# A change to a kernel

A Trainium2 kernel in raw Bass for eight cores. Each change is traced through the code before it is run; then its result is given, and at the end why.

## The inputs

From the reference program:

~~~python
kernel_name = 'mk_prb_d1_jaxref_1024_d9d627'
~~~

The reference program's inputs, by name, type and shape, before any split over the cores:

~~~text
L0_attn_x: float32 [16, 2048, 1024]
L0_attn_Wqkv: float32 [1024, 3072]
L0_attn_bqkv: float32 [3072]
L0_attn_Wproj: float32 [1024, 1024]
L0_attn_bproj: float32 [1024]
L0_attn_mapping: int32 [4096]
L0_ffn_w_gate: float32 [2816, 1024]
L0_ffn_w_up: float32 [2816, 1024]
L0_ffn_w_down: float32 [1024, 2816]
~~~

## The kernel

This version passes the check below. Parts that the changes do not touch are left out, as marked.

~~~python
import numpy as np
import ml_dtypes
import concourse.bass as bass
import concourse.mybir as mybir
from concourse.bass_utils import run_bass_kernel_spmd
from concourse.bass_core_rust import IndirectOffsetOnAxis
from contextlib import ExitStack
F32 = mybir.dt.float32
# ... lines 9 to 14 stand in the diff
SEQ = 2048
D = 1024
NT = SEQ // 128
NSEQ = 2
H = 16
I3 = 3072
FI = 2816
NKC = D // 128
NIC = FI // 128
SCALE = 0.125
# ... lines 25 to 33 stand in the diff
        self.v = 0
    def inc(self, inst, n=1):
        inst.then_inc(self.h, n)
        self.v += n
        return self.v
def build_nc(stage=9):
    bsub = stage - 30 if 30 <= stage < 40 else 99
    nc = bass.Bass("TRN2", target_bir_lowering=False)
    xin = nc.dram_tensor("xin", [NSEQ * SEQ, D], F32, kind="ExternalInput").ap()
    Wqkv = nc.dram_tensor("Wqkv", [D, I3], F32, kind="ExternalInput").ap()
    bqkv = nc.dram_tensor("bqkv", [1, I3], F32, kind="ExternalInput").ap()
    Wproj = nc.dram_tensor("Wproj", [D, D], F32, kind="ExternalInput").ap()
    bproj = nc.dram_tensor("bproj", [1, D], F32, kind="ExternalInput").ap()
    mapping = nc.dram_tensor("mapping", [4096, 1], I32, kind="ExternalInput").ap()
    wg = nc.dram_tensor("wg", [FI, D], F32, kind="ExternalInput").ap()
    wu = nc.dram_tensor("wu", [FI, D], F32, kind="ExternalInput").ap()
    wd = nc.dram_tensor("wd", [D, FI], F32, kind="ExternalInput").ap()
    ident_in = nc.dram_tensor("ident_in", [128, 128], BF16, kind="ExternalInput").ap()
    ones_in = nc.dram_tensor("ones_in", [1, 128], BF16, kind="ExternalInput").ap()
    etop_in = nc.dram_tensor("etop_in", [1, 128], BF16, kind="ExternalInput").ap()
    ebot_in = nc.dram_tensor("ebot_in", [1, 128], BF16, kind="ExternalInput").ap()
    ssel_in = nc.dram_tensor("ssel_in", [128, 128], BF16, kind="ExternalInput").ap()
    out = nc.dram_tensor("out", [NSEQ * SEQ, D], F32, kind="ExternalOutput").ap()
    qkv_dram = nc.dram_tensor("qkv_dram", [SEQ, I3], BF16, kind="Internal").ap()
    partial_dram = nc.dram_tensor("partial_dram", [NSEQ * SEQ, D], F32, kind="Internal").ap()
    kidx_dram = nc.dram_tensor("kidx_dram", [SEQ, 1], I32, kind="Internal").ap()
    with ExitStack() as st:
        sb = lambda n, s, d: st.enter_context(nc.sbuf_tensor(n, s, d))
        psb = lambda n, s, d: st.enter_context(nc.psum_tensor(n, s, d))
        mksem = lambda n: Sem(st.enter_context(nc.semaphore(n)))
        ld = mksem("ld")
        lg = mksem("lg")
        sv = mksem("sv")
        ss = mksem("ss")
        stn = mksem("stn")
        sout = mksem("sout")
        sp = mksem("sp")
        sq = mksem("sq")
        ident = sb("ident", [128, 128], BF16)
        ones_bf = sb("ones_bf", [1, 128], BF16)
        etop = sb("etop", [1, 128], BF16)
        ebot = sb("ebot", [1, 128], BF16)
        ssel = sb("ssel", [128, 128], BF16)
        onescol = sb("onescol", [128, 1], BF16)
        qidx = sb("qidx", [128, 16], I32)
        kidx = sb("kidx", [128, 16], I32)
        rs_all = sb("rs_all", [128, NSEQ * NT], F32)
        nmr_all = sb("nmr_all", [128, NSEQ * NT], F32)
        p1 = ExitStack()
        p1sb = lambda n, s, d: p1.enter_context(nc.sbuf_tensor(n, s, d))
        p1ps = lambda n, s, d: p1.enter_context(nc.psum_tensor(n, s, d))
        uneg = p1sb("uneg", [128, 16], F32)
        maskU = p1sb("maskU", [128, 1024], BF16)
        sc0 = p1sb("sc0", [128, 1024], F32)
        sc1 = p1sb("sc1", [128, 1024], F32)
        sc2 = p1sb("sc2", [128, 1024], F32)
        sc3 = p1sb("sc3", [128, 1024], F32)
        sc4 = p1sb("sc4", [128, 1024], F32)
        stats = p1sb("stats", [128, 16], F32)
        sexp = p1sb("sexp", [128, 1024], BF16)
        attn_tm = p1sb("attn_tm", [128, 1024], BF16)
        r_sb = p1sb("r_sb", [128, 16], F32)
        psQ = p1ps("psQ", [128, 512], F32)
        psU = p1ps("psU", [128, 512], F32)
        psA = p1ps("psA", [128, 1024], F32)
        psB = p1ps("psB", [128, 1024], F32)
        psT = p1ps("psT", [128, 1024], BF16)
        psS = p1ps("psS", [128, 32], F32)
        g0 = ExitStack()
        g0sb = lambda n, s, d: g0.enter_context(nc.sbuf_tensor(n, s, d))
        map_col = g0sb("map_col", [128, 16], I32)
        map_colf = g0sb("map_colf", [128, 16], F32)
        u_col = g0sb("u_col", [128, 16], F32)
        u_colbf = g0sb("u_colbf", [128, 16], BF16)
        m64 = g0sb("m64", [32, 1], I32)
        m64f = g0sb("m64f", [32, 4], F32)
        m64i = g0sb("m64i", [32, 1], I32)
        mseg = g0sb("mseg", [32, 256], I32)
        msegf = g0sb("msegf", [32, 256], F32)
        kidx32 = g0sb("kidx32", [32, 64], F32)
# ... lines 114 to 119 left out
        with nc.Block() as blk:
# ... lines 121 to 137 left out
            def _(vec):
# ... lines 139 to 152 left out
                sv.inc(vec.tensor_single_scalar(m64f[:, 0:1], m64f[:, 0:1], 1.0 / 256.0, ALU.mult))
# ... lines 154 to 162 left out
                sv.inc(vec.tensor_single_scalar(m64f[:, 3:4], m64f[:, 3:4], 256.0, ALU.mult))
# ... lines 164 to 169 left out
                sv.inc(vec.tensor_scalar(map_rowf[:], map_rowf[:], -1.0, 8e9, ALU.add, ALU.mult))
# ... lines 171 to 209 left out
        with nc.Block() as blk:
# ... lines 211 to 216 left out
            def _(vec):
                vec.wait_ge(stn.h, stn.v)
                sv.inc(vec.tensor_copy(maskU[:, 0:512], psA[:, 0:512]))
                sv.inc(vec.tensor_scalar(uneg[:], psS[:, 0:16], -1.0, 1e10, ALU.add, ALU.mult))
# ... lines 221 to 235 left out
        with ExitStack() as g1:
# ... lines 237 to 239 left out
            Wproj_sb = g1sb("Wproj_sb", [128, NKC, D], BF16)
# ... lines 241 to 252 left out
            bproj_bf = g1sb("bproj_bf", [1, D], BF16)
# ... lines 254 to 265 left out
            for seq in range(NSEQ if stage >= 5 else (1 if (stage >= 2 or stage >= 30) else 0)):
                if True:
# ... lines 268 to 287 left out
                    with nc.Block() as blk:
                        @blk.sync
                        def _(sync):
                            for t in range(T):
# ... lines 292 to 295 left out
                                sync.dma_start(out=xbA[t % 2][:],
                                               in_=xin[seq * SEQ + 128 * t:seq * SEQ + 128 * t + 128, :]).then_inc(ld.h, 16)
                                ld.v += 16
                        @blk.vector
                        def _(vec):
                            for t in range(T):
# ... lines 302 to 310 left out
                                sv.inc(vec.reciprocal(stats[:, 15:16], stats[:, 14:15]))
                                vec.wait_ge(ss.h, rstdv(t))
                                sv.inc(vec.tensor_scalar(sc2[:], xbA[t % 2][:], stats[:, 12:13],
                                                         rs_all[:, NT * seq + t:NT * seq + t + 1],
                                                         ALU.subtract, ALU.mult))
# ... lines 316 to 319 left out
                                sv.inc(vec.scalar_tensor_tensor(nmr_all[:, NT * seq + t:NT * seq + t + 1],
                                                                stats[:, 12:13], -1.0,
                                                                rs_all[:, NT * seq + t:NT * seq + t + 1],
                                                                ALU.mult, ALU.mult))
                        @blk.scalar
                        def _(scal):
                            for t in range(T + 1):
                                assert ss.v == csa(t), (t, ss.v)
                                if t <= T - 1:
                                    scal.wait_ge(sv.h, cva(t) + 5)
                                    ss.inc(scal.activation(rs_all[:, NT * seq + t:NT * seq + t + 1],
                                                           stats[:, 15:16], AF.Sqrt))
                                if t >= 1:
                                    scal.wait_ge(stn.h, txnv(t - 1))
                                    ss.inc(scal.copy(xnTA[(t - 1) % 2][:], psT[:]))
                                    for oc in range(6):
                                        scal.wait_ge(stn.h, qkvchunk(t - 1, oc))
                                        if t >= 2 and oc == 0:
                                            scal.wait_ge(sp.h, spA + t - 1)
                                        pq = psQ if oc % 2 == 0 else psU
                                        ss.inc(scal.copy(qkvA[(t - 1) % 2][:, 512 * oc:512 * (oc + 1)],
# ... lines 341 to 378 left out
                if stage >= 3 or stage >= 30:
# ... lines 380 to 417 left out
                    with nc.Block() as blk:
# ... lines 419 to 520 left out
                        def _(scal):
                            for j in range(T + 2):
                                if j >= 2:
                                    jj = j - 2
                                    scal.wait_ge(stn.h, EV[("attnT", jj)])
                                    ss.inc(scal.copy(attn_fm[:, :, 128 * jj:128 * (jj + 1)],
                                                     psT[:].rearrange("p (c t) -> p c t", t=128)))
                                    assert ss.v == EV[("fmcopy", jj)]
                                if j <= T - 1:
                                    scal.wait_ge(stn.h, EV[("tq", j)])
                                    ss.inc(scal.copy(QselT[:], psT[:]))
                                    scal.wait_ge(stn.h, EV[("tk", j)])
                                    ss.inc(scal.copy(KselT[:], psT[:]))
                                    scal.wait_ge(sv.h, EV[("subm", j)])
                                    ss.inc(scal.activation(sxB[j % 2][:], sc4[:], AF.Exp, scale=SCALE))
# ... lines 536 to 538 left out
                        def _(vec):
                            for j in range(T + 2):
                                if j <= T - 1:
# ... lines 542 to 546 left out
                                    sv.inc(vec.tensor_tensor(
# ... lines 548 to 550 left out
                                        ALU.add))
                                    vec.wait_ge(sv.h, sv.v)
                                    sv.inc(vec.tensor_reduce(stats[:, 0:16],
                                                             sc3[:].rearrange("p (h q) -> p h q", q=64),
                                                             AX.X, ALU.max))
                                    vec.wait_ge(sv.h, sv.v)
                                    sv.inc(vec.scalar_tensor_tensor(
# ... lines 558 to 561 left out
                                        ALU.add, ALU.subtract))
                                    assert sv.v == EV[("subm", j)]
                                if 1 <= j <= T:
                                    jj = j - 1
                                    vec.wait_ge(stn.h, EV[("pv", jj)])
                                    sv.inc(vec.tensor_scalar_add(r_sb[:], psS[:, 16 * (jj % 2):16 * (jj % 2) + 16], 1e-6))
                                    vec.wait_ge(sv.h, sv.v)
                                    sv.inc(vec.reciprocal(r_sb[:], r_sb[:]))
                                    vec.wait_ge(sv.h, sv.v)
                                    at = atB[jj % 2]
                                    if jj >= 2:
                                        vec.wait_ge(stn.h, EV[("attnT", jj - 2)])
                                    sv.inc(vec.tensor_tensor(
                                        at[:, 0:512].rearrange("p (g d) -> p g d", d=64),
                                        psQ[:].rearrange("p (g d) -> p g d", d=64),
                                        r_sb[:, 0:8].rearrange("p h -> p h ()").broadcast_to((128, 8, 64)),
                                        ALU.mult))
                                    sv.inc(vec.tensor_tensor(
                                        at[:, 512:1024].rearrange("p (g d) -> p g d", d=64),
                                        psU[:].rearrange("p (g d) -> p g d", d=64),
                                        r_sb[:, 8:16].rearrange("p h -> p h ()").broadcast_to((128, 8, 64)),
                                        ALU.mult))
                                    assert sv.v == EV[("evacTT", jj)]
                            assert sv.v == EV["end_cv"]
                if stage >= 4:
                    T = NT
                    cbC = [sc0, sc1]
                    pbC = [sc2, sc3]
                    svC, stnC, ldC, lgC, spC = sv.v, stn.v, ld.v, lg.v, sp.v
                    projv = lambda t: stnC + 2 * (t + 1)
                    addsv_c = lambda t: svC + 2 * (t + 1)
                    ldcv = lambda t: ldC + 16 * (t + 1)
                    with nc.Block() as blk:
                        @blk.sync
                        def _(sync):
                            for t in range(T):
                                if t >= 1:
                                    sync.wait_ge(ld.h, ldcv(t - 1))
                                if t >= 2:
                                    sync.wait_ge(sv.h, addsv_c(t - 2))
                                sync.dma_start(out=cbC[t % 2][:],
                                               in_=xin[seq * SEQ + 128 * t:seq * SEQ + 128 * t + 128, :]).then_inc(ld.h, 16)
                                ld.v += 16
                        @blk.tensor
                        def _(tensor):
                            for t in range(T):
                                assert stn.v == stnC + 2 * t
                                if t >= 2:
                                    tensor.wait_ge(sv.h, addsv_c(t - 2))
                                banks = (psQ[:], psU[:]) if t % 2 == 0 else (psA[:, 0:512], psA[:, 512:1024])
                                for oc in range(2):
                                    for c in range(NKC):
                                        tensor.matmul(banks[oc], attn_fm[:, c, 128 * t:128 * (t + 1)],
                                                      Wproj_sb[:, c, 512 * oc:512 * (oc + 1)],
                                                      start=(c == 0), stop=False)
                                    stn.inc(tensor.matmul(banks[oc], ones_bf[0:1, :],
                                                          bproj_bf[0:1, 512 * oc:512 * (oc + 1)],
                                                          start=False, stop=True))
                        @blk.vector
                        def _(vec):
                            for t in range(T):
                                assert sv.v == svC + 2 * t
                                vec.wait_ge(stn.h, projv(t))
                                vec.wait_ge(ld.h, ldcv(t))
                                if t >= 2:
                                    vec.wait_ge(sp.h, spC + t - 1)
                                banks = (psQ[:], psU[:]) if t % 2 == 0 else (psA[:, 0:512], psA[:, 512:1024])
                                sv.inc(vec.tensor_add(pbC[t % 2][:, 0:512], banks[0], cbC[t % 2][:, 0:512]))
                                sv.inc(vec.tensor_add(pbC[t % 2][:, 512:1024], banks[1], cbC[t % 2][:, 512:1024]))
                        @blk.gpsimd
                        def _(gpsimd):
                            for t in range(1, T + 1):
                                gpsimd.wait_ge(sv.h, addsv_c(t - 1))
                                gpsimd.dma_start(
                                    out=partial_dram[seq * SEQ + 128 * (t - 1):seq * SEQ + 128 * t, :],
                                    in_=pbC[(t - 1) % 2][:]).then_inc(lg.h, 16)
                                lg.v += 16
                                gpsimd.wait_ge(lg.h, lg.v)
                                gpsimd.sem_inc(sp.h, 1)
                                sp.v += 1
        p1.close()
        with ExitStack() as g2:
            g2sb = lambda n, s, d: g2.enter_context(nc.sbuf_tensor(n, s, d))
            g2ps = lambda n, s, d: g2.enter_context(nc.psum_tensor(n, s, d))
# ... lines 646 to 663 stand in the diff
            xsc = g2sb("xsc", [128, 64], F32)
            psG = [g2ps(f"psG{i}", [128, 512], F32) for i in range(3)]
            psV = [g2ps(f"psV{i}", [128, 512], F32) for i in range(3)]
            psD = [g2ps(f"psD{i}", [128, 512], F32) for i in range(2)]
            blocks = lambda ap: ap.rearrange("p (g s) -> p g s", s=16)
            spread = lambda ap, nb: ap.rearrange("p g -> p g ()").broadcast_to((128, nb, 16))
            chunks = []
            for wsrc, wdst, nrow, ncol, cw in [(wg, wgqT, NIC, D, D), (wu, wuqT, NIC, D, D), (wd, wdqT, NKC, FI, HU)]:
                for r in range(nrow):
# ... lines 673 to 683 stand in the diff
                    for c in range(NCH + 2):
                        if c < NCH:
                            wsrc, wdst, r, c0, cw = chunks[c]
# ... lines 687 to 693 stand in the diff
                            wsrc, wdst, r, c0, cw = chunks[b]
                            sync.wait_ge(w_out.h, b + 1)
                            wtrans[b % 2].inc(sync.dma_start_transpose(
                                out=wdst[:, c0 // 128:(c0 + cw) // 128, 128 * r:128 * (r + 1)],
                                in_=wc[b % 2][:, 0:cw]), 16)
                    sync.wait_ge(wtrans[0].h, wtrans[0].v)
                    sync.wait_ge(wtrans[1].h, wtrans[1].v)
                @blk.scalar
                def _(scal):
                    for c in range(NCH):
# ... lines 704 to 712 stand in the diff
                        pre = c < NCH
                        post = c >= 1
                        b = c - 1
# ... lines 716 to 764 stand in the diff
            NU = 2 * NTT
            UCH = [(0, 512), (512, 512), (1024, 384)]
            xld = [mksem(f"xld{i}") for i in range(2)]
            pld = [mksem(f"pld{i}") for i in range(2)]
            ost = [mksem(f"ost{i}") for i in range(2)]
# ... lines 770 to 781 stand in the diff
                def _(sync):
                    for r in range(2):
                        pld[r].inc(sync.dma_start(out=pp[r][:], in_=partial_dram[128 * r:128 * (r + 1), :]), 16)
                    for s in range(-5, NU + 5):
                        if s % 2 == 1:
# ... lines 787 to 794 stand in the diff
                                ost[r % 2].inc(sync.dma_start(out=out[128 * r:128 * (r + 1), :], in_=pp[r % 2][:]), 16)
                        else:
                            r = (s - 6) // 2 + 2
                            if 2 <= r < NTT:
                                sync.wait_ge(ost[r % 2].h, 16 * (r // 2))
                                pld[r % 2].inc(sync.dma_start(out=pp[r % 2][:],
                                                              in_=partial_dram[128 * r:128 * (r + 1), :]), 16)
                        u = s - 2
                        if 0 <= u < NU:
                            sync.wait_ge(h_out.h, u + 1)
                            if u >= 3:
                                sync.wait_ge(down_u.h, u - 2)
                            hqt[u % 3].inc(sync.dma_start_transpose(out=hqT[u % 3][:], in_=wc[u % 2][:]), 16)
                        if s % 2 == 0:
                            t = (s + 2) // 2
                            if 0 <= t < NTT:
                                sync.wait_ge(x_out.h, t + 1)
                                if t >= 2:
                                    sync.wait_ge(up_done.h, 6 * (t - 1))
                                xqt[t % 2].inc(sync.dma_start_transpose(out=xqT[t % 2][:], in_=xc[t % 2][:]), 16)
                    sync.wait_ge(ost[0].h, 16 * (NTT // 2))
                    sync.wait_ge(ost[1].h, 16 * (NTT // 2))
                @blk.tensor
                def _(tensor):
                    for s in range(NU + 3):
                        if s < NU:
                            t, half = s // 2, s % 2
                            if half == 0:
                                tensor.wait_ge(xqt[t % 2].h, 16 * (t // 2 + 1))
                            for c, (i0, iw) in enumerate(UCH):
                                g = 3 * s + c
                                if g >= 3:
                                    tensor.wait_ge(silu_ev.h, g - 2)
                                m = None
                                for k in range(NKC):
                                    m = tensor.matmul(psG[g % 3][:, 0:iw], xqT[t % 2][:, k, :],
                                                      wgqT[:, k, HU * half + i0:HU * half + i0 + iw],
                                                      start=(k == 0), stop=(k == NKC - 1))
                                gate_done.inc(m)
                                if g >= 3:
                                    tensor.wait_ge(copy_ev.h, g - 2)
                                for k in range(NKC):
                                    m = tensor.matmul(psV[g % 3][:, 0:iw], xqT[t % 2][:, k, :],
                                                      wuqT[:, k, HU * half + i0:HU * half + i0 + iw],
                                                      start=(k == 0), stop=(k == NKC - 1))
                                up_done.inc(m)
                        u = s - 3
                        if u >= 0:
                            r, half = u // 2, u % 2
                            tensor.wait_ge(hqt[u % 3].h, 16 * (u // 3 + 1))
                            if half == 0 and r >= 1:
                                tensor.wait_ge(resid.h, 2 * r)
                            m = None
                            for oc in range(2):
                                for k in range(HB):
                                    m = tensor.matmul(psD[oc][:], hqT[u % 3][:, k, :],
                                                      wdqT[:, HB * half + k, 512 * oc:512 * (oc + 1)],
                                                      start=(half == 0 and k == 0), stop=(half == 1 and k == HB - 1))
                            down_u.inc(m)
                @blk.scalar
# ... lines 855 to 881 stand in the diff
                                copy_ev.inc(scal.copy(su[s % 2][:, i0:i0 + iw], psV[g % 3][:, 0:iw]))
                        if s % 2 == 0:
# ... lines 884 to 890 stand in the diff
                    for s in range(-3, NU + 4):
                        r = (s - 5) // 2
                        if s % 2 == 1 and 0 <= r < NTT:
                            vec.wait_ge(down_u.h, 2 * (r + 1))
                            vec.wait_ge(pld[r % 2].h, 16 * (r // 2 + 1))
                            for oc in range(2):
                                resid.inc(vec.tensor_add(pp[r % 2][:, 512 * oc:512 * (oc + 1)], psD[oc][:],
# ... lines 898 to 913 stand in the diff
                        b = s - 2
# ... lines 915 to 968 stand in the diff
                            vec.wait_ge(x_e.h, t + 1)
                            x_m.inc(vec.tensor_scalar(xmg[:], xmg[:], 1.0, 96.0, ALU.max, ALU.mult))
                            vec.wait_ge(x_m.h, t + 1)
                            x_w.inc(vec.tensor_tensor(w, w, xmg[:], ALU.add))
# ... lines 973 to 979 stand in the diff
    s = np.zeros((128, 128), dtype=ml_dtypes.bfloat16)
    s[0, 0:64] = 1.0
    s[64, 64:128] = 1.0
    return s
def kernel(L0_attn_x, L0_attn_Wqkv, L0_attn_bqkv, L0_attn_Wproj, L0_attn_bproj,
           L0_attn_mapping, L0_ffn_w_gate, L0_ffn_w_up, L0_ffn_w_down):
    x = np.ascontiguousarray(np.asarray(L0_attn_x, dtype=np.float32).reshape(16 * SEQ, D))
    consts = dict(
        Wqkv=np.ascontiguousarray(np.asarray(L0_attn_Wqkv, np.float32)),
        bqkv=np.ascontiguousarray(np.asarray(L0_attn_bqkv, np.float32).reshape(1, I3)),
        Wproj=np.ascontiguousarray(np.asarray(L0_attn_Wproj, np.float32)),
        bproj=np.ascontiguousarray(np.asarray(L0_attn_bproj, np.float32).reshape(1, D)),
        mapping=np.ascontiguousarray(np.asarray(L0_attn_mapping, np.int32).reshape(4096, 1)),
        wg=np.ascontiguousarray(np.asarray(L0_ffn_w_gate, np.float32)),
        wu=np.ascontiguousarray(np.asarray(L0_ffn_w_up, np.float32)),
        wd=np.ascontiguousarray(np.asarray(L0_ffn_w_down, np.float32)),
        ident_in=np.eye(128, dtype=ml_dtypes.bfloat16),
        ones_in=np.ones((1, 128), dtype=ml_dtypes.bfloat16),
        etop_in=np.concatenate([np.ones((1, 64)), np.zeros((1, 64))], axis=1).astype(ml_dtypes.bfloat16),
        ebot_in=np.concatenate([np.zeros((1, 64)), np.ones((1, 64))], axis=1).astype(ml_dtypes.bfloat16),
        ssel_in=_ssel(),
    )
    nc = build_nc()
    in_maps = []
    for c in range(8):
        m = dict(consts)
        m["xin"] = np.ascontiguousarray(x[c * NSEQ * SEQ:(c + 1) * NSEQ * SEQ, :])
        in_maps.append(m)
    res = run_bass_kernel_spmd(nc, in_maps, core_ids=list(range(8)))
    outs = [np.asarray(res.results[c]["out"]) for c in range(8)]
    return np.concatenate(outs, axis=0).reshape(16, SEQ, D)
~~~

## The check

Each version is built for the chip and then run in the instruction-level simulator with its race detector on. The run must end, and the outputs must be finite and agree with the reference within bounds. A version can fail by a data race, a semaphore race, a deadlock, NaN or inf, wrong values, a read of memory that it has not written, or a refusal by the build. The simulator fills memory that was never written with NaN and refuses most reads of bytes that still belong to an earlier tile.

## Change 1, to the kernel above

~~~diff
--- before.py
+++ after.py
@@ -9,6 +9,7 @@
 BF16 = mybir.dt.bfloat16
 I32 = mybir.dt.int32
 U16 = mybir.dt.uint16
+I16 = mybir.dt.int16
 AF = mybir.ActivationFunctionType
 ALU = mybir.AluOpType
 AX = mybir.AxisListType
@@ -25,9 +26,7 @@
 HU = FI // 2
 HB = HU // 128
 NB = HU // 16
-CELL = 1.5 * 2.0 ** 21
-HALF = 0.125
-SHRINK = 1.0 + 2.0 ** -21
+QSCALE = 4.0 * (1.0 - 2.0 ** -22)
 class Sem:
     def __init__(self, handle):
         self.h = handle
@@ -646,18 +645,21 @@
             wgqT = g2sb("wgqT", [128, NKC, FI], BF16)
             wuqT = g2sb("wuqT", [128, NKC, FI], BF16)
             wdqT = g2sb("wdqT", [128, NIC, D], BF16)
-            sg = [g2sb(f"sg{i}", [128, HU], F32) for i in range(3)]
+            sg = [g2sb(f"sg{i}", [128, HU], F32) for i in range(2)]
             su = [g2sb(f"su{i}", [128, HU], F32) for i in range(2)]
             wc = [g2sb(f"wc{i}", [128, HU], BF16) for i in range(2)]
+            ki = [g2sb(f"ki{i}", [128, HU], I16) for i in range(2)]
+            xki = g2sb("xki", [128, D], I16)
             mg = g2sb("mg", [128, HU], BF16)
             hqT = [g2sb(f"hqT{i}", [128, HB, 128], BF16) for i in range(3)]
-            xb = [g2sb(f"xb{i}", [128, D], F32) for i in range(2)]
+            xb01 = g2sb("xb01", [128, 2 * D], F32)
+            xb = [xb01[:, 0:D], xb01[:, D:2 * D]]
             xc = [g2sb(f"xc{i}", [128, D], BF16) for i in range(2)]
             xmg = g2sb("xmg", [128, D], BF16)
             xqT = [g2sb(f"xqT{i}", [128, NKC, 128], BF16) for i in range(2)]
             pp = [g2sb(f"pp{i}", [128, D], F32) for i in range(2)]
-            am = g2sb("am", [128, NB], F32)
-            rs = g2sb("rs", [128, NB], F32)
+            am = [g2sb(f"am{i}", [128, NB], F32) for i in range(2)]
+            rs = [g2sb(f"rs{i}", [128, NB], F32) for i in range(2)]
             sc = [g2sb(f"hsc{i}", [128, NB], F32) for i in range(2)]
             xam = g2sb("xam", [128, 64], F32)
             xrs = g2sb("xrs", [128, 64], F32)
@@ -673,11 +675,12 @@
                     for c0 in range(0, ncol, cw):
                         chunks.append((wsrc, wdst, r, c0, cw))
             NCH = len(chunks)
+            wrow = [sg[0], sg[1], xb01]
             wload = [mksem(f"wload{i}") for i in range(3)]
             wtrans = [mksem(f"wtrans{i}") for i in range(2)]
-            w_am, w_rs, w_sc, w_rc, w_v = [mksem("w_" + n) for n in ("am", "rs", "sc", "rc", "v")]
-            w_ya, w_yb = mksem("w_ya"), mksem("w_yb")
-            w_vh, w_e, w_m, w_w, w_q, w_out = [mksem("w_" + n) for n in ("vh", "e", "m", "w", "q", "out")]
+            w_am, w_sc, w_rc, w_v = [mksem("w_" + n) for n in ("am", "sc", "rc", "v")]
+            w_k, w_vh = mksem("w_k"), mksem("w_vh")
+            w_e, w_m, w_w, w_q, w_out = [mksem("w_" + n) for n in ("e", "m", "w", "q", "out")]
             with nc.Block() as blk:
                 @blk.sync
                 def _(sync):
@@ -687,7 +690,7 @@
                             if c >= 3:
                                 sync.wait_ge(w_v.h, c - 2)
                             wload[c % 3].inc(sync.dma_start(
-                                out=sg[c % 3][:, 0:cw],
+                                out=wrow[c % 3][:, 0:cw],
                                 in_=wsrc[128 * r:128 * (r + 1), c0:c0 + cw]), 16)
                         if c >= 2:
                             b = c - 2
@@ -704,9 +707,12 @@
                         cw = chunks[c][4]
                         v = su[c % 2][:, 0:cw]
                         scal.wait_ge(w_v.h, c + 1)
-                        w_ya.inc(scal.activation(v, v, AF.Copy, bias=-HALF))
-                        scal.wait_ge(w_ya.h, c + 1)
-                        w_yb.inc(scal.activation(v, v, AF.Copy, bias=CELL))
+                        w_k.inc(scal.activation(ki[c % 2][:, 0:cw], v, AF.Copy, scale=QSCALE, bias=-0.5))
+                        scal.wait_ge(w_k.h, c + 1)
+                        if c >= 2:
+                            scal.wait_ge(wtrans[c % 2].h, 16 * (c // 2))
+                        w_vh.inc(scal.activation(wc[c % 2][:, 0:cw], ki[c % 2][:, 0:cw], AF.Copy,
+                                                 scale=0.25, bias=0.125))
                 @blk.vector
                 def _(vec):
                     for c in range(NCH + 1):
@@ -716,49 +722,41 @@
                         if pre:
                             cw = chunks[c][4]
                             nb = cw // 16
-                            wrow = sg[c % 3][:, 0:cw]
+                            wr = wrow[c % 3][:, 0:cw]
                             v = su[c % 2][:, 0:cw]
                         if post:
                             pw = chunks[b][4]
                             pb = pw // 16
-                            y = su[b % 2][:, 0:pw]
                             w = wc[b % 2][:, 0:pw]
                             m = mg[:, 0:pw]
                         if pre:
                             vec.wait_ge(wload[c % 3].h, 16 * (c // 3 + 1))
-                            w_am.inc(vec.tensor_reduce(am[:, 0:nb], blocks(wrow), AX.X, ALU.max,
+                            w_am.inc(vec.tensor_reduce(am[c % 2][:, 0:nb], blocks(wr), AX.X, ALU.max,
                                                        apply_absolute_value=True))
-                        if post:
-                            vec.wait_ge(w_yb.h, b + 1)
-                            if b >= 2:
-                                vec.wait_ge(wtrans[b % 2].h, 16 * (b // 2))
-                            w_vh.inc(vec.tensor_scalar(w, y, CELL, HALF, ALU.subtract, ALU.add))
-                        if pre:
-                            vec.wait_ge(w_am.h, c + 1)
-                            w_rs.inc(vec.tensor_scalar(rs[:, 0:nb], am[:, 0:nb], SHRINK / 6.0, SHRINK * 1e-12,
-                                                       ALU.mult, ALU.max))
-                            w_sc.inc(vec.tensor_scalar(sc[c % 2][:, 0:nb], am[:, 0:nb], 1.0 / 6.0, 1e-12,
-                                                       ALU.mult, ALU.max))
                         if post:
                             vec.wait_ge(w_vh.h, b + 1)
                             w_e.inc(vec.tensor_single_scalar(m.bitcast(U16), w.bitcast(U16), 0x7F80,
                                                              ALU.bitwise_and))
                         if pre:
-                            vec.wait_ge(w_rs.h, c + 1)
-                            w_rc.inc(vec.reciprocal(rs[:, 0:nb], rs[:, 0:nb]))
+                            vec.wait_ge(w_am.h, c + 1)
+                            w_sc.inc(vec.tensor_scalar(sc[c % 2][:, 0:nb], am[c % 2][:, 0:nb], 1.0 / 6.0, 1e-12,
+                                                       ALU.mult, ALU.max))
                         if post:
                             vec.wait_ge(w_e.h, b + 1)
                             w_m.inc(vec.tensor_scalar(m, m, 1.0, 96.0, ALU.max, ALU.mult))
                         if pre:
-                            vec.wait_ge(w_rc.h, c + 1)
-                            w_v.inc(vec.tensor_tensor(blocks(v), blocks(wrow), spread(rs[:, 0:nb], nb), ALU.mult))
+                            vec.wait_ge(w_sc.h, c + 1)
+                            w_rc.inc(vec.reciprocal(rs[c % 2][:, 0:nb], sc[c % 2][:, 0:nb]))
                         if post:
                             vec.wait_ge(w_m.h, b + 1)
                             w_w.inc(vec.tensor_tensor(w, w, m, ALU.add))
+                        if pre:
+                            vec.wait_ge(w_rc.h, c + 1)
+                            w_v.inc(vec.tensor_tensor(blocks(v), blocks(wr), spread(rs[c % 2][:, 0:nb], nb), ALU.mult))
+                        if post:
                             vec.wait_ge(w_w.h, b + 1)
                             w_q.inc(vec.tensor_tensor(w, w, m, ALU.subtract))
                             vec.wait_ge(w_q.h, b + 1)
-                            vec.wait_ge(w_sc.h, b + 1)
                             w_out.inc(vec.tensor_tensor(blocks(w), blocks(w), spread(sc[b % 2][:, 0:pb], pb),
                                                         ALU.mult))
             NTT = NSEQ * NT
@@ -770,12 +768,12 @@
             xqt = [mksem(f"xqt{i}") for i in range(2)]
             hqt = [mksem(f"hqt{i}") for i in range(3)]
             gate_done, up_done, down_u = mksem("gate_done"), mksem("up_done"), mksem("down_u")
-            silu_ev, copy_ev, h_ya, h_yb = mksem("silu_ev"), mksem("copy_ev"), mksem("h_ya"), mksem("h_yb")
-            x_n, x_ya, x_yb = mksem("x_n"), mksem("x_ya"), mksem("x_yb")
-            h_mul, h_am, h_rs, h_sc, h_rc, h_v = [mksem("h_" + n) for n in ("mul", "am", "rs", "sc", "rc", "v")]
-            h_vh, h_e, h_m, h_w, h_q, h_out = [mksem("h_" + n) for n in ("vh", "e", "m", "w", "q", "out")]
-            x_am, x_rs, x_sc, x_rc, x_v = [mksem("x_" + n) for n in ("am", "rs", "sc", "rc", "v")]
-            x_vh, x_e, x_m, x_w, x_q, x_out = [mksem("x_" + n) for n in ("vh", "e", "m", "w", "q", "out")]
+            silu_ev, copy_ev, h_k, h_vh = mksem("silu_ev"), mksem("copy_ev"), mksem("h_k"), mksem("h_vh")
+            x_n, x_k, x_vh = mksem("x_n"), mksem("x_k"), mksem("x_vh")
+            h_mul, h_am, h_sc, h_rc, h_v = [mksem("h_" + n) for n in ("mul", "am", "sc", "rc", "v")]
+            h_e, h_m, h_w, h_q, h_out = [mksem("h_" + n) for n in ("e", "m", "w", "q", "out")]
+            x_am, x_sc, x_rc, x_v = [mksem("x_" + n) for n in ("am", "sc", "rc", "v")]
+            x_e, x_m, x_w, x_q, x_out = [mksem("x_" + n) for n in ("e", "m", "w", "q", "out")]
             resid = mksem("resid")
             with nc.Block() as blk:
                 @blk.sync
@@ -787,8 +785,8 @@
                             t = (s + 5) // 2
                             if t < NTT:
                                 if t >= 2:
-                                    sync.wait_ge(x_vh.h, t - 1)
-                                xld[t % 2].inc(sync.dma_start(out=xb[t % 2][:], in_=xin[128 * t:128 * (t + 1), :]), 16)
+                                    sync.wait_ge(x_k.h, t - 1)
+                                xld[t % 2].inc(sync.dma_start(out=xb[t % 2], in_=xin[128 * t:128 * (t + 1), :]), 16)
                             r = (s - 5) // 2
                             if 0 <= r < NTT:
                                 sync.wait_ge(resid.h, 2 * (r + 1))
@@ -855,27 +853,30 @@
                 def _(scal):
                     for s in range(-4, NU + 2):
                         u = s - 2
-                        if 0 <= u < NU:
-                            v = sg[u % 3][:]
+                        t = (s + 2) // 2
+                        hq_now = 0 <= u < NU
+                        xq_now = s % 2 == 0 and 0 <= t < NTT
+                        if hq_now:
                             scal.wait_ge(h_v.h, u + 1)
-                            h_ya.inc(scal.activation(v, v, AF.Copy, bias=-HALF))
-                            scal.wait_ge(h_ya.h, u + 1)
-                            h_yb.inc(scal.activation(v, v, AF.Copy, bias=CELL))
-                        if s % 2 == 0:
-                            t = (s + 2) // 2
-                            if 0 <= t < NTT:
-                                v = xb[t % 2][:]
-                                scal.wait_ge(x_v.h, t + 1)
-                                x_ya.inc(scal.activation(v, v, AF.Copy, bias=-HALF))
-                                scal.wait_ge(x_ya.h, t + 1)
-                                x_yb.inc(scal.activation(v, v, AF.Copy, bias=CELL))
+                            h_k.inc(scal.activation(ki[u % 2][:], sg[u % 2][:], AF.Copy, scale=QSCALE, bias=-0.5))
+                        if xq_now:
+                            scal.wait_ge(x_v.h, t + 1)
+                            x_k.inc(scal.activation(xki[:], xb[t % 2], AF.Copy, scale=QSCALE, bias=-0.5))
+                        if hq_now:
+                            scal.wait_ge(h_k.h, u + 1)
+                            if u >= 2:
+                                scal.wait_ge(hqt[(u - 2) % 3].h, 16 * ((u - 2) // 3 + 1))
+                            h_vh.inc(scal.activation(wc[u % 2][:], ki[u % 2][:], AF.Copy, scale=0.25, bias=0.125))
+                        if xq_now:
+                            scal.wait_ge(x_k.h, t + 1)
+                            if t >= 2:
+                                scal.wait_ge(xqt[t % 2].h, 16 * (t // 2))
+                            x_vh.inc(scal.activation(xc[t % 2][:], xki[:], AF.Copy, scale=0.25, bias=0.125))
                         if 0 <= s < NU:
                             for c, (i0, iw) in enumerate(UCH):
                                 g = 3 * s + c
                                 scal.wait_ge(gate_done.h, g + 1)
-                                if c == 0 and s >= 3:
-                                    scal.wait_ge(h_vh.h, s - 2)
-                                silu_ev.inc(scal.activation(sg[s % 3][:, i0:i0 + iw], psG[g % 3][:, 0:iw], AF.Silu))
+                                silu_ev.inc(scal.activation(sg[s % 2][:, i0:i0 + iw], psG[g % 3][:, 0:iw], AF.Silu))
                                 scal.wait_ge(up_done.h, g + 1)
                                 if c == 0 and s >= 2:
                                     scal.wait_ge(h_mul.h, s - 1)
@@ -884,7 +885,7 @@
                             t = (s + 4) // 2
                             if t < NTT:
                                 scal.wait_ge(xld[t % 2].h, 16 * (t // 2 + 1))
-                                x_n.inc(scal.activation(xb[t % 2][:], xb[t % 2][:], AF.Identity,
+                                x_n.inc(scal.activation(xb[t % 2], xb[t % 2], AF.Identity,
                                                         bias=nmr_all[:, t:t + 1], scale=rs_all[:, t:t + 1]))
                 @blk.vector
                 def _(vec):
@@ -898,16 +899,14 @@
                                                          pp[r % 2][:, 512 * oc:512 * (oc + 1)]))
                         t = (s + 3) // 2
                         if s % 2 == 1 and t < NTT:
-                            xv = xb[t % 2][:]
+                            xv = xb[t % 2]
                             vec.wait_ge(x_n.h, t + 1)
                             x_am.inc(vec.tensor_reduce(xam[:], blocks(xv), AX.X, ALU.max,
                                                        apply_absolute_value=True))
                             vec.wait_ge(x_am.h, t + 1)
-                            x_rs.inc(vec.tensor_scalar(xrs[:], xam[:], SHRINK / 6.0, SHRINK * 1e-12,
-                                                       ALU.mult, ALU.max))
                             x_sc.inc(vec.tensor_scalar(xsc[:], xam[:], 1.0 / 6.0, 1e-12, ALU.mult, ALU.max))
-                            vec.wait_ge(x_rs.h, t + 1)
-                            x_rc.inc(vec.reciprocal(xrs[:], xrs[:]))
+                            vec.wait_ge(x_sc.h, t + 1)
+                            x_rc.inc(vec.reciprocal(xrs[:], xsc[:]))
                             vec.wait_ge(x_rc.h, t + 1)
                             x_v.inc(vec.tensor_tensor(blocks(xv), blocks(xv), spread(xrs[:], 64), ALU.mult))
                         u = s - 1
@@ -915,54 +914,42 @@
                         pre = 0 <= u < NU
                         post = 0 <= b < NU
                         if pre:
-                            h = sg[u % 3][:]
+                            h = sg[u % 2][:]
                             vec.wait_ge(silu_ev.h, 3 * (u + 1))
                             vec.wait_ge(copy_ev.h, 3 * (u + 1))
                             h_mul.inc(vec.tensor_mul(h, h, su[u % 2][:]))
                         if post:
-                            y = sg[b % 3][:]
                             w = wc[b % 2][:]
-                            vec.wait_ge(h_yb.h, b + 1)
-                            if b >= 2:
-                                vec.wait_ge(hqt[(b - 2) % 3].h, 16 * ((b - 2) // 3 + 1))
-                            h_vh.inc(vec.tensor_scalar(w, y, CELL, HALF, ALU.subtract, ALU.add))
                         if pre:
                             vec.wait_ge(h_mul.h, u + 1)
-                            h_am.inc(vec.tensor_reduce(am[:], blocks(h), AX.X, ALU.max, apply_absolute_value=True))
+                            h_am.inc(vec.tensor_reduce(am[u % 2][:], blocks(h), AX.X, ALU.max, apply_absolute_value=True))
                         if post:
                             vec.wait_ge(h_vh.h, b + 1)
                             h_e.inc(vec.tensor_single_scalar(mg[:].bitcast(U16), w.bitcast(U16), 0x7F80,
                                                              ALU.bitwise_and))
                         if pre:
                             vec.wait_ge(h_am.h, u + 1)
-                            h_rs.inc(vec.tensor_scalar(rs[:], am[:], SHRINK / 6.0, SHRINK * 1e-12,
-                                                       ALU.mult, ALU.max))
-                            h_sc.inc(vec.tensor_scalar(sc[u % 2][:], am[:], 1.0 / 6.0, 1e-12, ALU.mult, ALU.max))
+                            h_sc.inc(vec.tensor_scalar(sc[u % 2][:], am[u % 2][:], 1.0 / 6.0, 1e-12, ALU.mult, ALU.max))
                         if post:
                             vec.wait_ge(h_e.h, b + 1)
                             h_m.inc(vec.tensor_scalar(mg[:], mg[:], 1.0, 96.0, ALU.max, ALU.mult))
                         if pre:
-                            vec.wait_ge(h_rs.h, u + 1)
-                            h_rc.inc(vec.reciprocal(rs[:], rs[:]))
+                            vec.wait_ge(h_sc.h, u + 1)
+                            h_rc.inc(vec.reciprocal(rs[u % 2][:], sc[u % 2][:]))
                         if post:
                             vec.wait_ge(h_m.h, b + 1)
                             h_w.inc(vec.tensor_tensor(w, w, mg[:], ALU.add))
                         if pre:
                             vec.wait_ge(h_rc.h, u + 1)
-                            h_v.inc(vec.tensor_tensor(blocks(h), blocks(h), spread(rs[:], NB), ALU.mult))
+                            h_v.inc(vec.tensor_tensor(blocks(h), blocks(h), spread(rs[u % 2][:], NB), ALU.mult))
                         if post:
                             vec.wait_ge(h_w.h, b + 1)
                             h_q.inc(vec.tensor_tensor(w, w, mg[:], ALU.subtract))
                             vec.wait_ge(h_q.h, b + 1)
-                            vec.wait_ge(h_sc.h, b + 1)
                             h_out.inc(vec.tensor_tensor(blocks(w), blocks(w), spread(sc[b % 2][:], NB), ALU.mult))
                         t = (s + 2) // 2
                         if s % 2 == 0 and 0 <= t < NTT:
                             w = xc[t % 2][:]
-                            vec.wait_ge(x_yb.h, t + 1)
-                            if t >= 2:
-                                vec.wait_ge(xqt[t % 2].h, 16 * (t // 2))
-                            x_vh.inc(vec.tensor_scalar(w, xb[t % 2][:], CELL, HALF, ALU.subtract, ALU.add))
                             vec.wait_ge(x_vh.h, t + 1)
                             x_e.inc(vec.tensor_single_scalar(xmg[:].bitcast(U16), w.bitcast(U16), 0x7F80,
                                                              ALU.bitwise_and))
@@ -973,7 +960,6 @@
                             vec.wait_ge(x_w.h, t + 1)
                             x_q.inc(vec.tensor_tensor(w, w, xmg[:], ALU.subtract))
                             vec.wait_ge(x_q.h, t + 1)
-                            vec.wait_ge(x_sc.h, t + 1)
                             x_out.inc(vec.tensor_tensor(blocks(w), blocks(w), spread(xsc[:], 64), ALU.mult))
     return nc
 def _ssel():
~~~

### Trace

1. The diff, hunk by hunk.
 - Constants: adds `I16` and `QSCALE`, and drops `CELL`, `HALF`, `SHRINK`.
 - g2 buffers: `sg` goes 3→2. New are `ki` (2 × [128, HU] int16) and `xki` ([128, D] int16). `xb` becomes two halves of `xb01`, and `am`, `rs` become pairs.
 - Weight semaphores: `wrow = [sg[0], sg[1], xb01]`; `w_rs`, `w_ya`, `w_yb` go and `w_k` comes.
 - Weight sync: loads go to `wrow[c % 3]`.
 - Weight scalar: two activations, v→`ki`→`wc`.
 - Weight vector: the `w_vh` and `w_rs` ops go, and the order changes.
 - FFN semaphores: the same renaming for `h_` and `x_`.
 - FFN sync: the `xb` reload waits on `x_k`.
 - FFN scalar: `h_k`, `x_k`, `h_vh`, `x_vh`; silu writes `sg[s % 2]`.
 - FFN vector: the matching ops and waits.

2. Constants. The old path rounded v-0.125 to a multiple of 0.25. The new one takes k = int(4v(1-2^-22)-0.5) and then 0.25k+0.125. At v = 6 the fp32 value is 24-5.7e-6-0.5 = 23.499994, which to nearest is 23, giving 5.875. At v = -6 it is -24.499994, giving -24 and -5.875. At v = 0 the value -0.5 ties to 0, giving 0.125. The old path gives the same three. 5.875 is 47 × 0.125, six significant bits, so bf16 holds it exactly. int16 holds |k| ≤ 24. This rests on the float→int16 conversion rounding to nearest, on which the Trainium skill does not say; the arithmetic otherwise matches. The three roundings in sc, its reciprocal and the product cost about 3·2^-24, below 2^-22.

3. Does the g2 space still fit? `HU` = 1408, `HB` = 11, `NB` = 88. Bytes per partition:
 - `wgqT` 8·2816·2 = 45056, `wuqT` 45056, `wdqT` 22·1024·2 = 45056: 135168.
 - `sg` 2·5632 = 11264 → 146432. `su` 11264 → 157696.
 - `wc` 2·2816 = 5632 → 163328. `ki` 5632 → 168960. `xki` 2048 → 171008.
 - `mg` 2816 → 173824. `hqT` 3·2816 = 8448 → 182272.
 - `xb01` 8192 → 190464. `xc` 4096 → 194560. `xmg` 2048 → 196608.
 - `xqT` 2·8·128·2 = 4096 → 200704. `pp` 8192 → 208896.
 - `am`, `rs`, `sc` 3·704 = 2112 → 211008. `xam`, `xrs`, `xsc` 768 → 211776.

4. What lives under g2? Buffers from `sb` stay for the whole kernel: `ident`, `ones_bf`, `etop`, `ebot`, `ssel` at 256 each = 1280 (a one-row tensor still takes its bytes on every partition); `onescol` 2; `qidx` and `kidx` 64 each; `rs_all` and `nmr_all` 32·4 = 128 each. Sum 1666. `p1.close()` frees phase one before g2. Total 211776 + 1666 = 213442, before any alignment.

5. Against the limit: the Trainium skill's SBUF page gives 224 KiB active less 16 KiB of DMA descriptor scratch on trn2, 229376 - 16384 = 212992. The new total is 450 bytes above it. For the version before: `sg` had 5632 more; `ki` 5632, `xki` 2048 and the second `am` and `rs` (704) were absent. That is 213442 - 2752 = 210690, which fits with 2302 to spare. So the growth of 2752 bytes exceeds the room. `nc = bass.Bass("TRN2", target_bir_lowering=False)` asks for no smaller scratch, and the gpsimd DMAs use software descriptors. Dropping the third `sg` only pays for `ki`; `xki` is what overflows. The page marks 208 KiB as approximate, so the exact figure carries some doubt.

6. Remaining places: the weight pipeline. Load c waits `w_v >= c-2`, so v(c-3), the last reader of `wrow[c % 3]`, is done. `xb01` has 2048 columns against a `cw` of at most 1408. For c = 5: k(5) writes `ki[1]` after `w_v >= 6`. v(5) is issued after the vector's `w_vh >= 5`, so vh(3), reader of `ki[1]`, is done. `su[1]` is safe by the same wait. vh(5) writes `wc[1]` after `wtrans[1] >= 32`, the transposes of 1 and 3. The dropped `w_sc` wait before out is covered by `vec.wait_ge(w_sc.h, c + 1)` ahead of the reciprocal one trip earlier.

7. Could this pipeline lock? At vector trip c, e(c-1) needs vh(c-1), which needs the transpose of c-3. Sync issues that in its trip c-1 after w_out(c-3), from vector trip c-2. No cycle. On the last trip c = NCH only the post part runs, and it needs vh(NCH-1), which scalar issues.

8. FFN `sg` with two slots: silu(s) overwrites `sg[s % 2]`, read by k(s-2). Scalar has already waited `h_k >= s-1` before its vh, so the read is done. Vector's own accesses end at h_v(s-2), awaited before k. At s = 4: k(2), vh(2), then silu(4) on `sg[0]`. `su` is still held by `h_mul >= s-1`.

9. `ki[u % 2]`: k(u) waits h_v(u); vector issued that after h_e(u-1), which awaited `h_vh >= u`. vh(u-2) is finished. `wc[u % 2]`: at u = 4, `hqt[2] >= 16` is the transpose of 2. Sync issues it at s = 4, after h_out(2) from vector s = 4, and scalar needs it at s = 6. No cycle.

10. `xki`: x_k(t) waits x_v(t) at vector s = 2t-3; x_e(t-1), with its `x_vh >= t`, comes at s = 2t-4. Ordered. The `xb` reload for t waits `x_k >= t-1`, meaning k(t-2) is done, the last reader of that half now that vh reads `xki`. `xc` waits `xqt[t % 2] >= 16*(t//2)`, the transpose of t-2. `xsc` for t+1 is written at s = 2t-1 behind the wait on `x_am` for t+1, which vector issues after x_out(t) at s = 2t-2, so that read is done.

11. New operands: ScalarE reads and writes SBUF int16 with immediate scale and bias, at 2-byte-aligned starts. `xb[t % 2]` is already an AP slice. No old name (`w_ya`, `h_rs`, `CELL`) remains in the printed lines.

12. Weighing: the synchronisation of both pipelines closes and the rounding agrees given round-to-nearest. The sum of steps 3 to 5 does not close: 213442 bytes live against 212992, where the version before had 210690. Allocation comes before any run, so this would be met first. The forecast is a build refusal for lack of SBUF. The doubt left is the builder's exact limit and the int16 rounding.

Verdict before the run: the build refuses it (chance of passing: 24 in 100).

### Result

The version was refused by the build.

~~~text
AssertionError: ran out of SBUF while allocating tensor xam (dt.float32[128, 64]); need 256B, have 128B (base=229216, top=229344)
  line 988, in kernel: nc = build_nc()
  line 664, in build_nc: xam = g2sb("xam", [128, 64], F32)
  line 643, in <lambda>: g2sb = lambda n, s, d: g2.enter_context(nc.sbuf_tensor(n, s, d))
~~~

## Trying a fix

Steps 3 to 5 found this SBUF overflow. At `xam`, 229344 - 229216 leaves 128 bytes; `xam`, `xrs`, `xsc` need 768, so 640 are missing. The doubled `am` and `rs` cost 704. One buffer each closes it; existing waits already order their reuse.

~~~diff
--- before.py
+++ after.py
@@ -659,6 +659,6 @@
             xqT = [g2sb(f"xqT{i}", [128, NKC, 128], BF16) for i in range(2)]
             pp = [g2sb(f"pp{i}", [128, D], F32) for i in range(2)]
-            am = [g2sb(f"am{i}", [128, NB], F32) for i in range(2)]
-            rs = [g2sb(f"rs{i}", [128, NB], F32) for i in range(2)]
+            am = [g2sb("am", [128, NB], F32)] * 2
+            rs = [g2sb("rs", [128, NB], F32)] * 2
             sc = [g2sb(f"hsc{i}", [128, NB], F32) for i in range(2)]
             xam = g2sb("xam", [128, 64], F32)
~~~

The base falls by 704 to 228512; 768 more end at 229280, 64 below the top. Sharing adds reuse hazards: the next reduce into `am` follows the wait on `w_sc` or `h_sc`, and the next reciprocal into `rs` follows the wait on `w_vh` or `h_vh`, which stands behind the product that read it. What remains is the thin space margin and the float to int16 rounding, which no run has yet exercised. A pass is likely. Chance of passing: 82 in 100.

The patched version passed the check.

The run confirms that the space closes, with 64 bytes left by the forecast's count, and that sharing `am` and `rs` raises no race; the patched version was not run on a chip. It cures the fault for the check. Given up is the part of the change that doubled those two: both indices now name one buffer. The pass also covers the int16 conversion, but no run tested that hunk alone.

## Why change 1 failed

All tensors open together must end no higher than the allocator's top; the Trainium skill's SBUF page gives about 208 KiB usable. What protected the version before was spare room: it lacked `ki`, `xki` and the second `am` and `rs`, and its third `sg` paid only for `ki`. The growth of 2752 bytes met 2112 spare, once padding or unprinted use and the true top are counted.

On a chip. The build refuses this version, so no program exists and nothing reaches a chip.

The trace in hindsight. Steps 3 to 5 decided it. Their raw sum of 213442 recounts correctly. "450 bytes above it" is 640 by the message: with the scratch taken as 16384 bytes, 158 bytes of padding or unprinted use and 32 at the top come on top. "2302 to spare" is likewise 2112. Step 5 is false in "`xki` is what overflows": `xki` alone adds 2048, less than either spare figure, and only with the 704 of `am` and `rs` is the room exceeded. The doubt about the builder's limit is settled at `top=229344`. The int16 rounding in step 2 was a guess; the refusal does not test it, but the patched version keeps those lines and agreed with the reference within bounds in the simulator.

To carry over. When a change adds or doubles SBUF buffers in a kernel already near 208 KiB per partition, add up everything open at the same time, small pairs, padding and the 16 KiB scratch included, and set the growth against the spare bytes of the version before.
